# A change to a kernel

A Trainium2 kernel in raw Bass for eight cores. Each change is traced through the code before it is run; then its result is given, and at the end why.

## The kernel

This version passes the check below. Parts that the changes do not touch are left out, as marked.

~~~python
import numpy as np
import concourse.bass as bass
from concourse import mybir
ALU = mybir.AluOpType
ACT = mybir.ActivationFunctionType
F32 = mybir.dt.float32
F32R = mybir.dt.float32r
BF16 = mybir.dt.bfloat16
AX_X = mybir.AxisListType.X
CORES = 8
P = 128
D = 512
KT = D // P
# ... lines 14 to 17 left out
TT = OWN // P
HALO = 2
CH = 512
PRE = (SEQ - OWN) // CH
ROWS = PRE * CH + HALO + OWN
HEADS = 16
DH = 64
CD = 384
CT = CD // P
# ... lines 27 to 32 left out
INNER = 2048
IT = INNER // P
NI = INNER // D
# ... lines 36 to 41 left out
FLOOR = 1e-5
# ... lines 43 to 45 left out
CHUNKS = len(N)
# ... lines 47 to 53 left out
SPLITS = [KT * s for s in SHARES]
SPLIT0 = [sum(SPLITS[:c]) for c in range(CHUNKS + 1)]
WKV_PRE, WKV_OWN = 8, 13
RING = 5
RAW = 2
PANEL = KT * D
# ... lines 60 to 62 left out
class Chain:
    def __init__(self, eng, sem):
        self.eng, self.sem, self.k = eng, sem, 0
    def mark(self, ins):
        self.k += 1
        ins.then_inc(self.sem, 1)
        return self.k
    def settle(self, back=0):
        if self.k - back > 0:
            self.eng.wait_ge(self.sem, self.k - back)
def wait(eng, sem, value):
    if value > 0:
        eng.wait_ge(sem, value)
def build_program(nc, t):
# ... lines 77 to 79 left out
    def fixed(name, shape, dt=F32, at=None):
        size = int(np.prod(shape[1:])) * (2 if dt == BF16 else 4)
        size = (size + 31) // 32 * 32
        if at is None:
            at = place["at"]
            place["at"] = at + size
        at = (at + 31) // 32 * 32
        return nc.alloc_sbuf_tensor_at(name, list(shape), dt, offset=at).ap(), at + size
# ... lines 88 to 116 left out
    sums = small("sums", [P, 3, 5])
    mean = small("mean", [P, 3, 3])
# ... lines 119 to 122 left out
    SLOT = 2 * PANEL * 4
    w_hi = [fixed(f"w_hi{i}", [P, KT, D], F32R, ring0 + i * SLOT)[0] for i in range(RING)]
    w_lo = [fixed(f"w_lo{i}", [P, KT, D], F32R, ring0 + i * SLOT + PANEL * 4)[0] for i in range(RING)]
# ... lines 126 to 129 left out
    bo, _ = fixed("bo", [P, D], F32, area)
    at = work
    xi0 = at
    xi, at = fixed("tm_xi", [P, 2, KT, D], F32, at)
    hT0 = at
    hT, at = fixed("tm_hT", [P, KT, CH + 1], F32, at)
    mx0 = at
    mx, at = fixed("tm_mx", [P, 2 * KT * CH], F32, at)
    xh0 = at
    x_hi, at = fixed("tm_x_hi", [P, 2 * KT * CH], F32R, at)
    xl0 = at
    x_lo, at = fixed("tm_x_lo", [P, 2 * KT * CH], F32R, at)
    NO, NB = N[PRE], N[PRE + 1]
    ek, at = fixed("tm_ek", [P, 4 * NO], F32, at)
    ekv0 = at
    ekv, at = fixed("tm_ekv", [P, 4 * NO + 8], F32, at)
    ab0 = at
    ab, at = fixed("tm_ab", [P, 8 * NO + 16], F32, at)
    pulse, _ = fixed("tm_pulse", [P, CH], F32, at)
    yA_hi, at = fixed("tm_yA_hi", [P, KT, NO], F32R, at)
    yA_at = at
    yA_lo, at = fixed("tm_yA_lo", [P, KT, NO], F32R, at)
    fade, fade_end = fixed("tm_fade", [P, KT, CH], F32, ab0)
    assert fade_end <= ab0 + (8 * NO + 16) * 4
# ... lines 154 to 156 left out
    den = [den0, xi[:, :, KT - 1, D - NO:D]]
    er = [fixed("tm_er0", [P, 2, NO], F32, xl0 + spare_x)[0], fixed("tm_er1", [P, 2, NO], F32, er_at)[0]]
    yB_hi, yB_at = fixed("tm_yB_hi", [P, KT, NB], F32R, hT0)
    yB_lo, _ = fixed("tm_yB_lo", [P, KT, NB], F32R, yB_at)
# ... lines 161 to 169 stand in the diff
    k_hi, k_lo = [None, None], [None, None]
    k_lo[0], at = fixed("cm_k_lo0", [P, KT, OWN], F32R, at)
    cmx_hi, at = fixed("cm_x_hi", [P, KT, OWN], F32R, at)
    cmx_lo, at = fixed("cm_x_lo", [P, KT, OWN], F32R, at)
# ... lines 174 to 178 left out
    kb_hi, at = fixed("xa_kb_hi", [P, PAIRS, 2, KEYS], F32R, kv0)
    kb_lo, at = fixed("xa_kb_lo", [P, PAIRS, 2, KEYS], F32R, at)
    CMX = 2 * KT
    cm_hT, mx_at = fixed("cm_hT", [P, KT, OWN + 1], F32, at)
    cm_mx, mx_end = fixed("cm_mx", [P, CMX, HALF], F32, mx_at)
# ... lines 184 to 189 stand in the diff
    xx0 = at
    xa_hi, at = fixed("xa_x_hi", [P, KT, OWN], F32R, xx0)
    xa_lo, at = fixed("xa_x_lo", [P, KT, OWN], F32R, at)
    q_hi, at = fixed("xa_q_hi", [P, PAIRS, OWN], F32R, at)
    q_lo, at = fixed("xa_q_lo", [P, PAIRS, OWN], F32R, at)
    assert at <= kv0, (at, kv0)
    at = work
    ff_xl, at = fixed("ff_xl", [P, TT, D], F32, at)
    xq, at = fixed("ff_xq", [P, TT, D], BF16, at)
    xqT, at = fixed("ff_xqT", [P, KT, OWN], BF16, at)
    S, at = fixed("ff_S", [P, 2, D], F32, at)
    G, at = fixed("ff_G", [P, 2, INNER], F32, at)
    hq, at = fixed("ff_hq", [P, 2, INNER], BF16, at)
    hT2, at = fixed("ff_hT", [P, IT, P], BF16, at)
# ... lines 204 to 209 left out
    K, V, R, O, KEY0, CK, REC, KEY1, VAL0, KEY2, VAL1, KEY3, VAL2, VAL3, CV, Q0, Q1, O0, O1 = range(19)
# ... lines 211 to 238 left out
    wg, _ = fixed("ff_wg", [P, KT, INNER], BF16, ring0 + ff_slot[0] * SLOT)
    wu, _ = fixed("ff_wu", [P, KT, INNER], BF16, ring0 + ff_slot[1] * SLOT)
    wd, _ = fixed("ff_wd", [P, IT, D], BF16, ring0 + ff_slot[2] * SLOT)
# ... lines 242 to 245 left out
    ctx_k, _ = fixed("xa_ctx_k", [P, CT, HEADS * DH], F32, ring0 + (CK % RING) * SLOT)
    ctx_v, _ = fixed("xa_ctx_v", [P, CT, HEADS * DH], F32, ring0 + (CV % RING) * SLOT)
# ... lines 248 to 254 left out
    vec_in, real_in, bo_in, cT_in = sem("vec_in"), sem("real_in"), sem("bo_in"), sem("cT_in")
# ... lines 256 to 261 left out
    hi_done, lo_done = sem("hi_done"), sem("lo_done")
    mag_done, total_done, mean_done = sem("mag_done"), sem("total_done"), sem("mean_done")
    sums_done, mean_link = sem("sums_done"), sem("mean_link")
# ... lines 265 to 271 left out
    xn_done, hp_done, T_done = sem("xn_done"), sem("hp_done"), sem("T_done")
    hT_done, shift_done, part_done, mx_done = sem("hT_done"), sem("shift_done"), sem("part_done"), sem("mx_done")
    xhi_done, xlo_done = sem("xhi_done"), sem("xlo_done")
    k_done, v_done, r_done = sem("k_done"), sem("v_done"), sem("r_done")
# ... lines 276 to 278 left out
    out_done, res_done = sem("out_done"), sem("res_done")
    cm_stats, cm_scales, cm_hp_done = sem("cm_stats"), sem("cm_scales"), sem("cm_hp_done")
    base_done, cm_T_done, cm_hT_done = sem("base_done"), sem("cm_T_done"), sem("cm_hT_done")
    cm_halo_T_done, cm_shift_done = sem("cm_halo_T_done"), sem("cm_shift_done")
    cm_part_done, cm_mx_done = sem("cm_part_done"), sem("cm_mx_done")
    cm_xhi_done, cm_xlo_done = sem("cm_xhi_done"), sem("cm_xlo_done")
    part_val_done = sem("part_val_done")
    key_done, relu_done, sq_done = sem("key_done"), sem("relu_done"), sem("sq_done")
    khi_done, klo_done = sem("khi_done"), sem("klo_done")
    rec_done, gate_done = sem("rec_done"), sem("gate_done")
    val_done, gv_done, x1_done = sem("val_done"), sem("gv_done"), sem("x1_done")
    kv_zeroed, ctx_done, kv_hi_done, kv_done = sem("kv_zeroed"), sem("ctx_done"), sem("kv_hi_done"), sem("kv_done")
# ... lines 291 to 310 left out
    LNW, DECAY, FIRST, MIXES = 0, 1, 2, 3
# ... lines 312 to 318 left out
    pK = [bank(2), bank(3)]
# ... lines 320 to 331 left out
    pMean = bank(6)
# ... lines 333 to 339 left out
    pU = [bank(4), bank(3)]
    ff_pT = [bank(i).bitcast(BF16).rearrange("p (a n) -> p a n", n=P) for i in (5, 6)]
# ... lines 342 to 348 stand in the diff
        return x[:, o:o + n]
    def mx_part(c, n):
        return mx[:, n * N[c]:(n + 1) * N[c]]
# ... lines 352 to 360 left out
    with nc.Block() as block:
        @block.sync
        def _(sp):
            x = t["x"]
            def load_x(c):
                s = c % 2
                wait(sp, T_done, KT * (c - 1))
                r0 = START[c]
                if c == 0:
                    for i in range(KT):
                        sp.dma_start(xi[:, s, i, :], x[r0 + i * P:r0 + (i + 1) * P, :]).then_inc(x0_in[i], 16)
# ... lines 372 to 374 left out
                elif c == PRE:
                    sp.dma_start(xi[:, s, 0, :], x[r0:r0 + P, :]).then_inc(x_in[s], 16)
# ... lines 377 to 381 left out
            def load_raw(i):
                kind, n = stream[i]
                if i >= RAW:
                    k0, n0 = stream[i - RAW]
                    if k0 == "w":
                        sp.wait_ge(lo_done, place_in_order[n0] + 1)
                    elif k0 == "m":
                        sp.wait_ge(mag_done, n0 + 1)
                    else:
                        sp.wait_ge(quant_done, n0 + 1)
                src = source[n] if kind == "w" else ff_panel(n)
                sp.dma_start(raw[i % RAW][:, :, :], src).then_inc(raw_in[i % RAW], 16)
            sp.dma_start(vec[:, :, :], t["vectors"]).then_inc(vec_in, 16)
# ... lines 395 to 398 left out
            sp.dma_start(real[:, :], t["real"]).then_inc(real_in, 16)
# ... lines 400 to 406 left out
            sp.dma_start(cT[:, :, :], t["ctx_T"].rearrange("(k p) n -> p k n", p=P)).then_inc(cT_in, 16)
            early = raw_at[("w", KEY1)]
            for i in range(6, early + 1):
# ... lines 410 to 422 stand in the diff
                load_raw(i)
            for tt in range(TT):
                sp.wait_ge(y2_done, tt + 1)
                sp.dma_start(t["out"][tt * P:(tt + 1) * P, :], xt[:, 1 + tt, :]).then_inc(stored, 16)
            sp.wait_ge(stored, 16 * TT)
        @block.gpsimd
        def _(pool):
# ... lines 430 to 466 left out
            def tm_layernorm(c):
                link.settle()
                for i, tile in enumerate(TILES[c]):
                    g.tensor_scalar(xt[:, tile - FIRST_OWN_TILE, :], xi[:, c % 2, i, :], sc[:, 0, tile:tile + 1],
                                    sc[:, 1, tile:tile + 1], ALU.mult, ALU.add).then_inc(xn_done, 1)
            def tm_numerators(c, h):
                pool.wait_ge(wkv, wkv_before(c, h) + WKV_OWN - 3)
                y = num[c - PRE][:, 2 * h:2 * h + 2, 0:N[c]]
                g.tensor_tensor(y, y, ab_of(c)[:, :, 0, 0:N[c]], ALU.add).then_inc(num_done, 1)
# ... lines 476 to 507 left out
            cm_link = Chain(pool, cm_scales)
            def cm_token_scales(a, b):
# ... lines 510 to 513 left out
                cm_link.mark(g.tensor_tensor(s0, var, eps[:, 1, a:b], ALU.add))
                cm_link.settle()
                cm_link.mark(g.tensor_tensor(s1, s1, s0, ALU.add))
                cm_link.settle()
                cm_link.mark(g.tensor_tensor(s0, s1, half[:, a:b], ALU.pow))
            for a, b in CM_GROUPS:
                cm_token_scales(a, b)
# ... lines 521 to 533 stand in the diff
                    s = [ln_sc[:, which, i, a:b] for i in range(4)]
                    pool.wait_ge(stat, 2 * b)
                    chain.mark(g.tensor_tensor(s[2], var, eps[:, 0, a:b], ALU.add))
                    chain.mark(g.tensor_tensor(s[3], zero[:, a:b], m, ALU.subtract))
                    chain.settle()
                    chain.mark(g.tensor_tensor(s[0], s[2], half[:, a:b], ALU.pow))
                    chain.settle()
                    chain.mark(g.tensor_tensor(s[1], s[3], s[0], ALU.mult))
            def quantised(i):
                j = raw_at[("f", i)]
                if i < 2 * NI:
                    pool.wait_ge(*panel_used[FF_AFTER[i // NI]])
# ... lines 546 to 548 left out
                g.tensor_scalar(ff_dest(i), raw[j % RAW][:, :, :], 1.0, -MAGIC, ALU.mult,
                                ALU.add).then_inc(quant_done, 1)
            layernorm_scales(0, LN_GROUPS, xa_stats, Chain(pool, xa_scales))
            quantised(0)
            pool.wait_ge(bo_in, 16)
            pool.wait_ge(xa_norm_done, TT)
            for tt in range(TT):
                g.tensor_tensor(xt[:, 1 + tt, :], xt[:, 1 + tt, :], bo[:, :], ALU.add).then_inc(bo_done, 1)
# ... lines 557 to 568 left out
            def round_x(tt):
                pool.wait_ge(xround, tt + 1)
                g.tensor_scalar(xq[:, tt, :], ff_xl[:, tt, :], 1.0, -MAGIC, ALU.mult, ALU.add).then_inc(xq_done, 1)
# ... lines 572 to 576 left out
            for tt in range(TT):
# ... lines 578 to 580 left out
                for n in range(2 if tt < TT - 1 else 1):
                    pool.wait_ge(hround, 2 * tt + n + 1)
                    wait(pool, hT_ready, 2 * (tt - 2) + n + 1)
                    hs_ = slice(n * INNER // 2, (n + 1) * INNER // 2)
                    g.tensor_scalar(hq[:, tt % 2, hs_], G[:, tt % 2, hs_], 1.0, -MAGIC, ALU.mult,
                                    ALU.add).then_inc(hq_done, 1)
        @block.scalar
        def _(act):
# ... lines 589 to 593 left out
            def weight_high(n):
                i = raw_at[("w", n)]
                act.wait_ge(raw_in[i % RAW], 16 * (i // RAW + 1))
                if n >= RING:
                    act.wait_ge(*panel_used[n - RING])
                s.activation(w_hi[n % RING][:, :, :], raw[i % RAW][:, :, :], ACT.Copy).then_inc(hi_done, 1)
# ... lines 600 to 607 stand in the diff
                                 scale=sc[:, 2, tile:tile + 1]).then_inc(hp_done, 1)
            def tm_transposed(c):
                n = N[c]
                if c:
                    act.wait_ge(mx_done, SPLIT0[c])
                    s.activation(hT[:, :, 0], hT[:, :, N[c - 1]], ACT.Copy).then_inc(shift_done, 1)
                    act.wait_ge(shift_done, c)
                    act.wait_ge(xlo_done, SPLIT0[c])
# ... lines 616 to 619 left out
                for k in range(KT):
                    act.wait_ge(T_done, KT * c + k + 1)
# ... lines 622 to 627 stand in the diff
                             scale=gain[:, i, k:k + 1]).then_inc(part_done, 1)
# ... lines 629 to 647 stand in the diff
                if m % 2 == 0 and c:
                    act.wait_ge(wkv, wkv_before(c - 1, h) + WKV_PRE if c < PRE else wkv_before(PRE, 0) if c == PRE else
                                wkv_before(c - 1, h) + WKV_OWN)
                s.activation(ek_pair(c, h)[:, m % 2, :], pK[m % 2][:, 0:n], ACT.Exp).then_inc(ek_done, 1)
                if c >= PRE:
                    s.activation(ekt[h][:, m % 2, 0:n], pK[m % 2][:, 0:n], ACT.Exp,
                                 bias=vec[:, FIRST, m:m + 1]).then_inc(ekt_done, 1)
            def tm_receptance(c, m):
                if c >= PRE:
                    act.wait_ge(r_done, KT * (c - PRE) + m + 1)
                    s.activation(er[m // 2][:, m % 2, 0:N[c]], pR[m % 2][:, 0:N[c]], ACT.Exp,
                                 scale=-1.0).then_inc(er_done, 1)
            def magnitudes(i):
# ... lines 661 to 663 left out
                s.activation(w, w, ACT.Abs, accum_out=sums[:, i // NI, i % NI:i % NI + 1]).then_inc(mag_done, 1)
            def tm_y_high(c, h):
                for m in range(2):
# ... lines 667 to 676 stand in the diff
            tm_normalise(1)
            weights = iter([R, O, KEY0])
            mags = iter(range(MAGS_TM))
            for c in range(PRE):
                if c:
                    tm_highs(c, 1)
# ... lines 683 to 686 left out
                tm_normalise(c + 2)
# ... lines 688 to 730 left out
            def cm_part(half_, n):
                i = 2 * KT * half_ + n
                wait(act, cm_xlo_done, i - CMX + 1)
                s.activation(cm_mx[:, n, :], cm_pT[half_][n % KT], ACT.Copy,
                             scale=gain[:, 3 + n // KT, n % KT:n % KT + 1]).then_inc(cm_part_done, 1)
            def cm_high(half_, n):
                act.wait_ge(cm_mx_done, 2 * KT * half_ + n + 1)
                dest = cmx_hi if n < KT else k_hi[1]
                s.activation(dest[:, n % KT, half_ * HALF:(half_ + 1) * HALF], cm_mx[:, n, :],
                             ACT.Copy).then_inc(cm_xhi_done, 1)
            def cm_transposed(half_):
                o = 1 + half_ * HALF
                for n in range(KT + 2):
                    if n < KT:
                        act.wait_ge(cm_T_done, KT * half_ + n // 2 * 2 + 2)
# ... lines 746 to 750 left out
            def kv_high(part):
                act.wait_ge(kv_zeroed, 2 * part + 2)
                for b in range(2):
                    act.wait_ge(ctx_done, 2 * part + b + 1)
                    for hi, _, src in context_blocks(part, b, ctx_banks[part][b], kb_hi, kb_lo, vb_hi, vb_lo):
                        s.activation(hi, src, ACT.Copy).then_inc(kv_hi_done, 1)
            def cm_k_high(j):
# ... lines 758 to 763 left out
                s.activation(k_hi[m // KT % 2][:, m % KT, cols], r, ACT.Copy).then_inc(khi_done, 1)
# ... lines 765 to 777 left out
            for n in range(KT, 2 * KT):
                cm_high(1, n)
# ... lines 780 to 786 stand in the diff
                if tt == 1:
                    kv_high(0)
# ... lines 789 to 794 left out
            for gi, (a, b) in enumerate(LN_GROUPS):
                act.wait_ge(xa_scales, 4 * (gi + 1))
                for tt in range(a, b):
                    s.activation(xa_xl[:, tt, :], xt[:, 1 + tt, :], ACT.Identity, bias=ln_sc[:, 0, 1, tt:tt + 1],
                                 scale=ln_sc[:, 0, 0, tt:tt + 1]).then_inc(xa_norm_done, 1)
            for k in range(KT):
                act.wait_ge(xa_T_done, k + 1)
                s.activation(xa_hi[:, k, :], xa_pT[k], ACT.Copy).then_inc(xa_hi_done, 1)
            weight_high(O1)
            kv_high(1)
            def q_high(i):
                act.wait_ge(q_done, i + 1)
                s.activation(q_hi[:, i, :], pQ[i % 2], ACT.Copy, scale=SCALE).then_inc(qhi_done, 1)
            def exponentials(u):
# ... lines 809 to 811 left out
                for h in range(GH):
                    ins = s.activation(E[:, u % SLOTS, h, :], pS[u % 4][:, h, :], ACT.Exp,
                                       bias=nm[:, u % SLOTS, h:h + 1], accum_out=sm[:, u % SLOTS, h:h + 1])
                ins.then_inc(exp_done, 1)
            def p_high(u):
                gq, tt = u // TT, u % TT
                act.wait_ge(pT_done, u + 1)
                if u == 0:
                    act.wait_ge(*panel_used[Q1])
                if tt == 0:
                    wait(act, pv_done, 2 * (gq - 1))
                s.activation(p_hi[gq % 2][:, :, tt * P:(tt + 1) * P], pP[u % 2], ACT.Copy).then_inc(phi_done, 1)
            def o_high(i):
                act.wait_ge(pv_done, i + 1)
                s.activation(q_hi[:, i, :], pW[i % 2], ACT.Copy).then_inc(ohi_done, 1)
            def raise_late(i):
# ... lines 828 to 830 left out
                act.wait_ge(mean_done, 1)
                s.activation(w, w, ACT.Identity, bias=magic[:, :],
                             scale=mean[:, i // NI, 1:2]).then_inc(late_up, 1)
# ... lines 834 to 863 left out
            def silu(tt, n):
                i = NI * tt + n
                act.wait_ge(g_done, i + 1)
                wait(act, prod_done, i - 1)
# ... lines 868 to 874 left out
            def take_h(tt):
                for n in range(2 if tt < TT - 1 else 1):
                    act.wait_ge(hT_ready, 2 * tt + n + 1)
                    if n == 0:
                        wait(act, down_done, tt)
                    s.activation(hT2[:, n * IT // 2:(n + 1) * IT // 2, :], pH[n], ACT.Copy).then_inc(hT2_done, 1)
# ... lines 881 to 892 left out
        def _(dve):
# ... lines 894 to 901 left out
            v.tensor_scalar(rest[:, 0:3, :], vec[:, MIXES:MIXES + 3, :], -1.0, 1.0, ALU.mult,
                            ALU.add).then_inc(tables_done, 1)
            v.tensor_scalar(rest[:, 3:5, :], vec[:, MIXES2:MIXES2 + 2, :], -1.0, 1.0, ALU.mult,
                            ALU.add).then_inc(tables_done, 1)
            stat = Chain(dve, stats)
            def tm_statistics(c):
                stat.settle()
                if c:
                    dve.wait_ge(x_in[c % 2], [0, 16, 16, 48, 32][c])
                for i in range(len(TILES[c])):
# ... lines 912 to 917 stand in the diff
                assert stat.k == stats_after(c)
            def weight_low(n):
                i = raw_at[("w", n)]
                dve.wait_ge(hi_done, place_in_order[n] + 1)
                v.tensor_tensor(w_lo[n % RING][:, :, :], raw[i % RAW][:, :, :],
                                w_hi[n % RING][:, :, :].bitcast(F32), ALU.subtract).then_inc(lo_done, 1)
            def tm_mix(c, parts):
                wait(dve, shift_done, c)
                for n in parts:
                    i, k = n // KT, n % KT
                    dve.wait_ge(part_done, SPLIT0[c] + n + 1)
                    a = mx_part(c, n)
                    v.scalar_tensor_tensor(out=a, in0=hT[:, k, 0:N[c]], scalar=rest[:, i, k:k + 1], in1=a,
                                           op0=ALU.mult, op1=ALU.add).then_inc(mx_done, 1)
            def tm_lows(c, i):
                for n in range(i * KT, i * KT + KT):
                    dve.wait_ge(xhi_done, SPLIT0[c] + n + 1)
                    xh, xl = (x_part(b, c, i, n % KT) for b in (x_hi, x_lo))
                    v.tensor_tensor(xl, mx_part(c, n), xh.bitcast(F32), ALU.subtract).then_inc(xlo_done, 1)
            steps = Chain(dve, wkv)
            def tm_fade(m):
                dve.wait_ge(ew_done, 1)
                dve.wait_ge(pulse_done, 2)
                decay = ew[:, m:m + 1].broadcast_to([P, CH])
                v.tensor_tensor_scan(fade[:, m, ::-1], decay, pulse[:, :], 0.0, ALU.mult,
                                     ALU.add).then_inc(fade_done, 1)
# ... lines 944 to 947 left out
            def tm_state(c, h):
# ... lines 949 to 967 left out
                dve.wait_ge(v_done, g)
# ... lines 969 to 976 left out
            def tm_recurrence(c, h):
# ... lines 978 to 987 left out
                wait(dve, num_done, pairs)
# ... lines 989 to 997 left out
                dve.wait_ge(v_done, g)
# ... lines 999 to 1012 left out
                wait(dve, y_done, 2 * (pairs - 1))
                steps.mark(v.scalar_tensor_tensor(out=dn, in0=et, scalar=1e-8, in1=state[:, :, 1, 0:n],
                                                  op0=ALU.add, op1=ALU.add))
                dve.wait_ge(er_done, g - KT * PRE)
                steps.settle()
                steps.mark(v.scalar_tensor_tensor(out=dn, in0=er[h][:, :, 0:n], scalar=1.0, in1=dn,
                                                  op0=ALU.add, op1=ALU.mult))
                steps.mark(v.tensor_scalar(carry[:, ms, :], state[:, :, :, n], real[:, c + 1:c + 2], None, ALU.mult))
            def tm_reciprocals(c, h):
                dve.wait_ge(wkv, wkv_before(c, h) + WKV_OWN - 1)
                for m in range(2):
                    dn = den[h][:, m, 0:N[c]]
                    v.reciprocal(dn, dn).then_inc(recip_y, 1)
            def tm_residual(j):
                dve.wait_ge(out_done, j + 1)
# ... lines 1028 to 1038 stand in the diff
            tm_mix(0, range(KT))
            tm_lows(0, 0)
            tm_statistics(1)
            weight_low(V)
            tm_mix(0, range(KT, SPLITS[0]))
# ... lines 1044 to 1054 stand in the diff
            tm_lows(1, 0)
            weight_low(next(weights))
            for c in range(1, PRE):
# ... lines 1058 to 1062 left out
                weight_low(next(weights))
# ... lines 1064 to 1097 left out
            def cm_low(half_, n):
# ... lines 1099 to 1101 left out
                v.tensor_tensor(lo[:, n % KT, cols], cm_mx[:, n, :], hi[:, n % KT, cols].bitcast(F32),
                                ALU.subtract).then_inc(cm_xlo_done, 1)
            def cm_mix(half_, n):
# ... lines 1105 to 1108 left out
                v.scalar_tensor_tensor(out=a, in0=cm_hT[:, k, o:o + HALF], scalar=rest[:, 3 + n // KT, k:k + 1], in1=a,
                                       op0=ALU.mult, op1=ALU.add).then_inc(cm_mx_done, 1)
            def kv_low(part):
                for b in range(2):
                    dve.wait_ge(kv_hi_done, 4 * part + 2 * b + 2)
                    for hi, lo, src in context_blocks(part, b, ctx_banks[part][b], kb_hi, kb_lo, vb_hi, vb_lo):
                        v.tensor_tensor(lo, src, hi.bitcast(F32), ALU.subtract).then_inc(kv_done, 1)
            def cm_relu(j):
                dve.wait_ge(key_done, j + 1)
                m, cols, r = key_block(j, rl)
                if j >= KT:
                    dve.wait_ge(klo_done, j - 3 if j < 2 * KT else j - 1)
# ... lines 1121 to 1123 left out
            def cm_k_low(j):
# ... lines 1125 to 1127 left out
                v.tensor_tensor(k_lo[i][:, m % KT, cols], r, k_hi[i][:, m % KT, cols].bitcast(F32),
                                ALU.subtract).then_inc(klo_done, 1)
# ... lines 1130 to 1143 left out
            weight_low(KEY1)
# ... lines 1145 to 1150 left out
            for j in range(KT, 2 * KT):
                cm_relu(j)
                if j == KT + 1:
                    weight_low(VAL0)
# ... lines 1155 to 1164 stand in the diff
                        weight_low(n)
                if m % KT:
# ... lines 1167 to 1183 stand in the diff
                    chain.mark(v.bn_stats(st[:, tt, :], xt[:, 1 + tt, :]))
                chain.settle()
                for tt in tiles:
# ... lines 1187 to 1193 stand in the diff
                dve.wait_ge(base_done, tt + 1)
                dve.wait_ge(gv_done, tt + 1)
                v.tensor_tensor(xt[:, 1 + tt, :], xt[:, 1 + tt, :], cm_acc[tt], ALU.add).then_inc(x1_done, 1)
                for a, b in LN_GROUPS:
# ... lines 1198 to 1200 left out
            def quantise_up(i):
                j = raw_at[("f", i)]
                w = raw[j % RAW][:, :, :]
                dve.wait_ge(raw_in[j % RAW], 16 * (j // RAW + 1))
                dve.wait_ge(mean_done, 1)
                v.tensor_scalar(w, w, mean[:, i // NI, 1:2], MAGIC, ALU.mult, ALU.add).then_inc(up_done, 1)
            def quantise_clamp(i):
                w = raw[raw_at[("f", i)] % RAW][:, :, :]
                if i < 2 * NI:
                    dve.wait_ge(up_done, i + 1)
# ... lines 1211 to 1218 stand in the diff
                                ALU.subtract).then_inc(xa_lo_done, 1)
            weight_low(O1)
# ... lines 1221 to 1225 left out
            def reciprocals(u):
                dve.wait_ge(exp_done, u + 1)
                v.reciprocal(sm[:, u % SLOTS, :], sm[:, u % SLOTS, :]).then_inc(recip_done, 1)
# ... lines 1229 to 1238 left out
            def maxima(u):
# ... lines 1240 to 1242 left out
                v.tensor_reduce(nm[:, u % SLOTS, :], pS[u % 4], AX_X, ALU.max, negate=True).then_inc(max_done, 1)
            mlink.settle()
            for i in range(PAIRS):
                q_low(i)
# ... lines 1247 to 1254 stand in the diff
                    maxima(u + 1)
                if 1 <= u <= UNITS:
# ... lines 1257 to 1259 left out
                if u in FFQ_STEPS:
                    quantise_up(FFQ_EARLY + FFQ_STEPS.index(u))
                if u - 1 in FFQ_STEPS:
                    quantise_clamp(FFQ_EARLY + FFQ_STEPS.index(u - 1))
                if u in SPLIT:
                    o_low(SPLIT[u])
                if u - 1 in LATE_STEPS:
                    quantise_clamp(2 * NI + LATE_STEPS.index(u - 1))
            xchain = Chain(dve, xscale)
            ff_stat = Chain(dve, ff_stats)
            def residual(tt):
                dve.wait_ge(xo_done, tt + 1)
                dve.wait_ge(bo_done, tt + 1)
                v.tensor_tensor(xt[:, 1 + tt, :], xt[:, 1 + tt, :], xa_out[tt], ALU.add).then_inc(x2_done, 1)
# ... lines 1274 to 1300 left out
            def product(tt, n):
# ... lines 1302 to 1304 left out
                if n == 0:
                    wait(dve, hq_done, 2 * (tt - 1))
# ... lines 1307 to 1309 left out
            def magnitude(tt, n):
                dve.wait_ge(prod_done, NI * tt + n + 1)
# ... lines 1312 to 1326 left out
            def last_half():
# ... lines 1328 to 1333 left out
                v.tensor_scalar(hq[:, tt % 2, half_cols], h, 1.0, -MAGIC, ALU.mult, ALU.add).then_inc(last_hq, 1)
# ... lines 1335 to 1338 left out
            def mlp_residual(tt):
                dve.wait_ge(down_done, tt + 1)
                r = xt[:, 1 + tt, :]
                v.scalar_tensor_tensor(out=r, in0=pD, scalar=hs[:, tt % 2, 3:4], in1=r,
                                       op0=ALU.mult, op1=ALU.add).then_inc(y2_done, 1)
# ... lines 1344 to 1365 left out
        def _(pe):
            mm = nc.tensor.matmul
            transpose = nc.tensor.transpose
            pe.wait_ge(ident_done, 3)
            def tm_transposes(c):
                tiles = TILES[c]
                pe.wait_ge(hp_done, tiles[-1] + 1)
                wait(pe, part_done, SPLIT0[c])
# ... lines 1374 to 1381 left out
            def tm_project(c, m, i, out, signal):
                cols = slice(m * P, (m + 1) * P)
                xh, xl = ([x_part(b, c, i, k) for k in range(KT)] for b in (x_hi, x_lo))
                for k in range(KT):
                    if m == 0:
                        pe.wait_ge(xhi_done, SPLIT0[c] + i * KT + k + 1)
                    mm(out[:, 0:N[c]], w_hi[i][:, k, cols], xh[k], start=k == 0, stop=False)
                    mm(out[:, 0:N[c]], w_lo[i][:, k, cols], xh[k], start=False, stop=False)
                for k in range(KT):
                    if m == 0:
# ... lines 1392 to 1401 stand in the diff
            def tm_values(c, m):
                g = KT * c + m
                if g == 0:
                    pe.wait_ge(lo_done, V + 1)
# ... lines 1406 to 1408 left out
                tm_project(c, m, 1, pV[:, m % 2, :], v_done)
            def tm_receptance(c, m):
                if c == PRE and m == 0:
                    pe.wait_ge(lo_done, R + 1)
                    pe.wait_ge(part_done, SPLIT0[PRE + 1])
                wait(pe, er_done, KT * (c - PRE) + m - 1)
                tm_project(c, m, 2, pR[m % 2], r_done)
            def tm_output(j, ks):
# ... lines 1417 to 1421 left out
                for k in ks:
                    pe.wait_ge(ylo_done, KT * (c - PRE) + k + 1)
                    for i, (a, w) in enumerate(((yh, w_hi[O]), (yl, w_hi[O]), (yh, w_lo[O]))):
                        ins = mm(pOut[j], a[:, k, o:o + P], w[:, k, :], start=k == 0 and i == 0,
                                 stop=k == KT - 1 and i == 2)
                if ks[-1] == KT - 1:
# ... lines 1428 to 1435 stand in the diff
                tm_values(c, 1)
                if c == 0:
# ... lines 1438 to 1441 left out
                tm_keys(c, 2)
                tm_keys(c, 3)
# ... lines 1444 to 1448 left out
            pe.wait_ge(lo_done, O + 1)
            pe.wait_ge(er_done, 2 * KT)
            pe.wait_ge(part_done, SPLIT0[CHUNKS])
# ... lines 1452 to 1468 left out
            def cm_transposes(half_):
                for k in range(KT):
# ... lines 1471 to 1473 left out
                    ins.then_inc(cm_T_done, 1)
            def cm_key_hi(wh, wl, j, k):
                m, tokens, _ = key_block(j, rl)
# ... lines 1477 to 1479 left out
            def cm_key_lo(wh, j, k):
                m, tokens, _ = key_block(j, rl)
                cols = slice(m % KT * P, (m % KT + 1) * P)
                return mm(cm_psum(j), wh[:, k, cols], cmx_lo[:, k, tokens], start=False, stop=k == KT - 1)
            def cm_first_keys(half_, m0):
                pe.wait_ge(lo_done, place_in_order[KEY0] + 1)
# ... lines 1486 to 1702 left out
            def transpose_h(tt):
                for n in range(2):
# ... lines 1705 to 1709 left out
                    wait(pe, hT2_done, 2 * tt + n - 1)
# ... lines 1711 to 1714 left out
            def down(tt):
                wait(pe, y2_done, tt)
                pe.wait_ge(x2_done, 3)
                pe.wait_ge(quant_done, 3 * NI)
# ... lines 1719 to 1743 left out
        at = j // 2 % 2 * HALF
# ... lines 1745 to 1748 left out
def context_blocks(part, b, bank, kb_hi, kb_lo, vb_hi, vb_lo):
    blocks = []
    pairs = slice(4 * b, 4 * b + 4)
    for h in range(2):
# ... lines 1753 to 1756 left out
        else:
            src = bank.rearrange("p (m n) -> p m n", n=P)[:, :, rows]
            blocks.append((vb_hi[:, pairs, h, rows], vb_lo[:, pairs, h, rows], src))
    return blocks
SLOTS = 6
LAG = 4
# ... lines 1763 to 1770 stand in the diff
X_AFTER = [(0, 1), (1, NI - 1), (2, 0)]
H_AFTER = [NI - 2] * (TT - 1) + [NI - 1]
XSC = 6
def kernel(**inputs):
    import concourse.bacc as bacc
# ... lines 1776 to 1802 left out
    for core in range(CORES):
        b, q = divmod(core, PER_SEQ)
        rows = np.zeros((ROWS, D), x.dtype)
        end = (q + 1) * OWN
        rows[max(0, ROWS - end):] = x[b, max(0, end - ROWS):end]
# ... lines 1808 to 1814 stand in the diff
    t["out"] = nc.dram_tensor("out", (OWN, D), F32, kind="ExternalOutput").ap()
    build_program(nc, t)
    res = run_bass_kernel_spmd(nc, in_maps, core_ids=list(range(CORES))).results
    parts = [res[c]["out"] for c in range(CORES)]
    return np.concatenate(parts, axis=0).reshape(SEQS, SEQ, D)
~~~

## The check

Each version is built for the chip and then run in the instruction-level simulator with its race detector on. The run must end, and the outputs must be finite and agree with the reference within bounds. A version can fail by a data race, a semaphore race, a deadlock, NaN or inf, wrong values, a read of memory that it has not written, or a refusal by the build. The simulator fills memory that was never written with NaN and refuses most reads of bytes that still belong to an earlier tile. The race detector takes semaphore waits and drains, with what follows from them, as order. Queue order serves between TensorE's matmuls and transposes, except in the row-tile case below; on another engine it does not order a compute instruction's write after an earlier compute instruction's read, whatever the distance. It also counts as data races, when nothing orders them, two engines on one PSUM bank and 32-partition quadrant, reads included; two matmuls from different row tiles of one tiling mode into one bank and quadrant; and two Pool instructions in which different Q7 cores both read or both write the same 16 partitions, the cores being counted from each operand's start partition. A wait on an engine's compute instruction covers its earlier compute instructions. Most reads of SBUF or PSUM bytes last written under another tensor's name are refused, padding included.

## Change 1, to the kernel above

~~~diff
--- before.py
+++ after.py
@@ -161,9 +161,9 @@
     y_hi, y_lo = [yA_hi, yB_hi], [yA_lo, yB_lo]
     num = [fixed("tm_numA", [P, KT, NO], F32, yA_at)[0], fixed("tm_numB", [P, KT, NB], F32, yB_at)[0]]
     assert at <= nc.sbuf_usable_end, (at, nc.sbuf_usable_end)
+    tm_end = at
     at = work
     cm_hp, _ = fixed("cm_hp", [P, 5, D], F32, at)
-    x_own, _ = fixed("x_own", [P, TT, D], F32, at)
     gate, _ = fixed("cm_gate", [P, TT, D], F32, at)
     rl, at = fixed("cm_rl", [P, 2, OWN], F32, at + 5 * D * 4)
     at = max(at, hT0)
@@ -184,6 +184,9 @@
     assert mx_end <= nc.sbuf_usable_end
     vb_hi, at = fixed("xa_vb_hi", [P, PAIRS, 2, P], F32R, at)
     vb_lo, kv_end = fixed("xa_vb_lo", [P, PAIRS, 2, P], F32R, at)
+    spare = max(tm_end, kv_end)
+    x_own, x_own_end = fixed("x_own", [P, TT, D], F32, spare)
+    assert x_own_end <= nc.sbuf_usable_end
     at = work
     xa_xl, _ = fixed("xa_xl", [P, TT, D], F32, at)
     E, at = fixed("xa_E", [P, SLOTS, GH, KEYS], F32, at)
@@ -342,7 +345,7 @@
     pH = [bank(i).bitcast(BF16).rearrange("p (a n) -> p a n", n=P) for i in (5, 6)]
     pD = bank(2)
     CM_GROUPS = [(0, 3), (3, 4), (4, 5)]
-    LN_GROUPS = [(0, 3), (3, 4)]
+    LN_GROUPS = [(0, 2), (2, 3), (3, 4)]
     def x_part(x, c, i, k):
         n = N[c]
         o = [k * n, KT * CH + k * n, (KT + k) * n if k < KT - 1 else KT * CH + KT * n][i]
@@ -410,13 +413,13 @@
                 load_raw(i)
             sp.wait_ge(*panel_used[CK - RING])
             sp.dma_start(ctx_k[:, :, :], t["w_k"].rearrange("(k p) n -> p k n", p=P)).then_inc(ck_in, 16)
-            sp.wait_ge(cm_T_done, 2 * KT)
             r0 = PRE * CH + HALO
             sp.dma_start(x_own[:, :, :], x[r0:r0 + OWN, :].rearrange("(t p) f -> p t f", p=P)).then_inc(own_in, 16)
-            sp.dma_start(bo[:, :], t["bias"]).then_inc(bo_in, 16)
             last = raw_at[("w", VAL3)]
             for i in range(early + 1, last + 1):
                 load_raw(i)
+            sp.wait_ge(cm_T_done, 2 * KT)
+            sp.dma_start(bo[:, :], t["bias"]).then_inc(bo_in, 16)
             sp.wait_ge(*panel_used[CV - RING])
             sp.dma_start(ctx_v[:, :, :], t["w_v"].rearrange("(k p) n -> p k n", p=P)).then_inc(cv_in, 16)
             for i in range(last + 1, len(stream)):
@@ -521,13 +524,14 @@
             pool.wait_ge(out_done, OUTS)
             for b in (kb_hi, kb_lo):
                 g.memset(b[:, :, :, :].bitcast(F32), 0.0).then_inc(kv_zeroed, 1)
+            pool.wait_ge(cm_xlo_done, 4 * KT)
+            for b in (vb_hi, vb_lo):
+                g.memset(b[:, :, :, :].bitcast(F32), 0.0).then_inc(kv_zeroed, 1)
             pool.wait_ge(own_in, 16)
+            pool.wait_ge(klo_done, 3 * KT)
             for tt in range(TT):
                 pool.wait_ge(cm_hp_done, tt + 2)
                 g.tensor_tensor(xt[:, 1 + tt, :], xt[:, 1 + tt, :], x_own[:, tt, :], ALU.add).then_inc(base_done, 1)
-            pool.wait_ge(cm_xlo_done, 4 * KT)
-            for b in (vb_hi, vb_lo):
-                g.memset(b[:, :, :, :].bitcast(F32), 0.0).then_inc(kv_zeroed, 1)
             def layernorm_scales(which, groups, stat, chain):
                 for a, b in groups:
                     m, var = ln_mv[:, which, a:b, 0], ln_mv[:, which, a:b, 1]
@@ -600,8 +604,6 @@
             def tm_normalise(c):
                 act.wait_ge(scale_done, c + 1)
                 for i, tile in enumerate(TILES[c]):
-                    if c == 0 and i % 2:
-                        continue
                     if c >= PRE:
                         act.wait_ge(xn_done, tile - FIRST_OWN_TILE + 1)
                     s.activation(xi[:, c % 2, i, :], xi[:, c % 2, i, :], ACT.Identity, bias=sc[:, 3, tile:tile + 1],
@@ -622,6 +624,8 @@
                     s.activation(hT[:, k, 1:n + 1], tm_pT(c, k), ACT.Copy,
                                  scale=vec[:, LNW, k:k + 1]).then_inc(hT_done, 1)
                     tm_part(c, k)
+                    if c == 0 and k:
+                        tm_high(c, 0, k - 1)
             def tm_part(c, n):
                 i, k = n // KT, n % KT
                 s.activation(mx_part(c, n), tm_pT(c, k), ACT.Copy,
@@ -629,19 +633,20 @@
             def tm_parts(c):
                 for n in range(KT, SPLITS[c]):
                     tm_part(c, n)
+            def tm_high(c, i, k):
+                n = i * KT + k
+                act.wait_ge(mx_done, SPLIT0[c] + n + 1)
+                if k == 0:
+                    if i < 2:
+                        wait(act, [k_done, v_done][i], KT * c)
+                    elif c == PRE:
+                        act.wait_ge(v_done, KT * c)
+                    else:
+                        act.wait_ge(r_done, KT * (c - PRE))
+                s.activation(x_part(x_hi, c, i, k), mx_part(c, n), ACT.Copy).then_inc(xhi_done, 1)
             def tm_highs(c, i):
-                done = [k_done, v_done, r_done][i]
                 for k in range(KT):
-                    n = i * KT + k
-                    act.wait_ge(mx_done, SPLIT0[c] + n + 1)
-                    if k == 0:
-                        if i < 2:
-                            wait(act, done, KT * c)
-                        elif c == PRE:
-                            act.wait_ge(v_done, KT * c)
-                        else:
-                            act.wait_ge(r_done, KT * (c - PRE))
-                    s.activation(x_part(x_hi, c, i, k), mx_part(c, n), ACT.Copy).then_inc(xhi_done, 1)
+                    tm_high(c, i, k)
             def tm_exponentials(c, m):
                 n, h = N[c], m // 2
                 act.wait_ge(k_done, KT * c + m + 1)
@@ -667,10 +672,9 @@
                     k = 2 * h + m
                     act.wait_ge(y_done, KT * (c - PRE) + k + 1)
                     s.activation(y_hi[c - PRE][:, k, 0:N[c]], num[c - PRE][:, k, 0:N[c]], ACT.Copy).then_inc(yhi_done, 1)
-            tm_normalise(0)
             weight_high(K)
             tm_transposed(0)
-            tm_highs(0, 0)
+            tm_high(0, 0, KT - 1)
             weight_high(V)
             tm_parts(0)
             tm_highs(0, 1)
@@ -780,7 +784,7 @@
             weight_high(VAL0)
             for j in range(KT, 2 * KT):
                 cm_k_high(j)
-            act.wait_ge(base_done, TT)
+            act.wait_ge(cm_T_done, 2 * KT)
             for tt in range(TT):
                 act.wait_ge(rec_done, tt + 1)
                 s.activation(gate[:, tt, :], cm_pR[tt], ACT.Sigmoid).then_inc(gate_done, 1)
@@ -912,6 +916,9 @@
                     if c == 0:
                         dve.wait_ge(x0_in[i], 16)
                     stat.mark(v.bn_stats(st[:, i, :], xi[:, c % 2, i, :]))
+                    if c == 0 and i == 0:
+                        for m in range(3):
+                            tm_fade(m)
                 stat.settle()
                 for i, tile in enumerate(TILES[c]):
                     stat.mark(v.bn_aggr(mv[:, tile, :], st[:, i, :]))
@@ -1028,11 +1035,10 @@
                 dve.wait_ge(xn_done, j + 1)
                 v.tensor_tensor(xt[:, j, :], pOut[j], xt[:, j, :], ALU.add).then_inc(res_done, 1)
             tm_statistics(0)
-            tm_fade(0)
             dve.wait_ge(setup, 2)
             dve.wait_ge(tables_done, 4)
             dve.wait_ge(scale_done, 1)
-            for i in range(1, KT, 2):
+            for i in range(KT):
                 v.tensor_scalar(xi[:, 0, i, :], xi[:, 0, i, :], sc[:, 2, i:i + 1], sc[:, 3, i:i + 1], ALU.mult,
                                 ALU.add).then_inc(hp_done, 1)
             weight_low(K)
@@ -1044,11 +1050,9 @@
             tm_lows(0, 1)
             dve.wait_ge(real_in, 16)
             weights = iter([R, O, KEY0])
-            tm_fade(1)
             tm_chunk_decay(0)
             tm_statistics(2)
             tm_recurrence(0, 0)
-            tm_fade(2)
             tm_fade(3)
             tm_chunk_decay(1)
             tm_mix(1, range(SPLITS[1]))
@@ -1155,10 +1159,10 @@
                 if j > KT:
                     cm_k_low(j - 1)
             cm_k_low(2 * KT - 1)
-            kv_low(0)
             for m in range(KT, IT):
                 cm_relu(m + KT)
-                if m == KT:
+                if m == KT + 1:
+                    kv_low(0)
                     weight_low(KEY2)
                 for kind, n in AFTER_KEY[m - 1 - KT] if m > KT else ():
                     if kind == "w":
@@ -1167,17 +1171,6 @@
                     cm_k_low(m + KT - 1)
                 if m % KT == KT - 1:
                     cm_k_low(m + KT)
-            for n in range(3):
-                dve.wait_ge(mag_done, NI * (n + 1))
-                v.tensor_reduce(sums[:, n, 4:5], sums[:, n, 0:4], AX_X, ALU.add).then_inc(sums_done, 1)
-            mlink = Chain(dve, mean_link)
-            weight_low(Q1)
-            dve.wait_ge(total_done, 3)
-            mlink.mark(v.tensor_scalar(mean[:, :, 0], pMean[:, 0:3], 1.0 / (D * INNER), FLOOR, ALU.mult, ALU.max))
-            mlink.settle()
-            mlink.mark(v.tensor_scalar(mean[:, :, 2], mean[:, :, 0], 1.0 / 127.0, None, ALU.mult))
-            v.reciprocal(mean[:, :, 1], mean[:, :, 0]).then_inc(mean_done, 1)
-            weight_low(O0)
             def ln_statistics(which, tiles, chain):
                 chain.settle()
                 for tt in tiles:
@@ -1187,7 +1180,19 @@
                     chain.mark(v.bn_aggr(ln_mv[:, which, tt, :], st[:, tt, :]))
             xa_stat = Chain(dve, xa_stats)
             cm_stat.settle()
+            for n in range(3):
+                dve.wait_ge(mag_done, NI * (n + 1))
+                v.tensor_reduce(sums[:, n, 4:5], sums[:, n, 0:4], AX_X, ALU.add).then_inc(sums_done, 1)
+            weight_low(Q1)
+            mlink = Chain(dve, mean_link)
             for tt in range(TT):
+                if tt == 2:
+                    dve.wait_ge(total_done, 3)
+                    mlink.mark(v.tensor_scalar(mean[:, :, 0], pMean[:, 0:3], 1.0 / (D * INNER), FLOOR, ALU.mult,
+                                               ALU.max))
+                    mlink.settle()
+                    mlink.mark(v.tensor_scalar(mean[:, :, 2], mean[:, :, 0], 1.0 / 127.0, None, ALU.mult))
+                    v.reciprocal(mean[:, :, 1], mean[:, :, 0]).then_inc(mean_done, 1)
                 dve.wait_ge(val_done, tt + 1)
                 dve.wait_ge(gate_done, tt + 1)
                 v.tensor_tensor(cm_acc[tt], gate[:, tt, :], cm_acc[tt], ALU.mult).then_inc(gv_done, 1)
@@ -1211,8 +1216,7 @@
                 else:
                     dve.wait_ge(late_up, i - 2 * NI + 1)
                 v.tensor_scalar(w, w, MAGIC - 1.0, MAGIC + 1.0, ALU.max, ALU.min).then_inc(clamp_done, 1)
-            quantise_up(0)
-            quantise_clamp(0)
+            weight_low(O0)
             for k in range(KT):
                 dve.wait_ge(xa_hi_done, k + 1)
                 v.tensor_tensor(xa_lo[:, k, :], xa_pT[k], xa_hi[:, k, :].bitcast(F32),
@@ -1247,8 +1251,8 @@
                 if i == 0:
                     kv_low(1)
                 if i in FFQ_QUERIES:
-                    quantise_up(FFQ_QUERIES.index(i) + 1)
-                    quantise_clamp(FFQ_QUERIES.index(i) + 1)
+                    quantise_up(FFQ_QUERIES.index(i))
+                    quantise_clamp(FFQ_QUERIES.index(i))
             maxima(0)
             for u in range(STEPS + 1):
                 if u + 1 < UNITS:
@@ -1392,10 +1396,22 @@
                         pe.wait_ge(xlo_done, SPLIT0[c] + i * KT + k + 1)
                     ins = mm(out[:, 0:N[c]], w_hi[i][:, k, cols], xl[k], start=False, stop=k == KT - 1)
                 ins.then_inc(signal, 1)
+            def tm_first_keys():
+                pe.wait_ge(lo_done, K + 1)
+                xh, xl = ([x_part(b, 0, 0, k) for k in range(KT)] for b in (x_hi, x_lo))
+                for k in range(KT):
+                    pe.wait_ge(xhi_done, k + 1)
+                    for m in range(2):
+                        for w in (w_hi[K], w_lo[K]):
+                            mm(pK[m], w[:, k, m * P:(m + 1) * P], xh[k], start=k == 0 and w is w_hi[K], stop=False)
+                for m in range(2):
+                    for k in range(KT):
+                        if m == 0:
+                            pe.wait_ge(xlo_done, k + 1)
+                        ins = mm(pK[m], w_hi[K][:, k, m * P:(m + 1) * P], xl[k], start=False, stop=k == KT - 1)
+                    ins.then_inc(k_done, 1)
             def tm_keys(c, m):
                 g = KT * c + m
-                if g == 0:
-                    pe.wait_ge(lo_done, K + 1)
                 wait(pe, ek_done, g - 1)
                 wait(pe, ekt_done, g - KT * PRE - 1)
                 tm_project(c, m, 0, pK[m % 2], k_done)
@@ -1428,8 +1444,11 @@
                     ins.then_inc(out_done, 1)
             tm_transposes(0)
             for c in range(CHUNKS):
-                tm_keys(c, 0)
-                tm_keys(c, 1)
+                if c == 0:
+                    tm_first_keys()
+                else:
+                    tm_keys(c, 0)
+                    tm_keys(c, 1)
                 if 0 < c < CHUNKS - 1:
                     tm_transposes(c + 1)
                 tm_values(c, 0)
@@ -1763,8 +1782,8 @@
 STEPS = UNITS + LAG + 3
 WEIGHTED = {TT * (i // 2 + 1) + LAG + 1 + i % 2: i for i in range(PAIRS)}
 SPLIT = {u + (2 if i < PAIRS - 2 else 1): i for u, i in WEIGHTED.items()}
-FFQ_QUERIES = [2, 3, 5]
-FFQ_EARLY = 1 + len(FFQ_QUERIES)
+FFQ_QUERIES = [1, 3, 5, 6]
+FFQ_EARLY = len(FFQ_QUERIES)
 FFQ_STEPS = [2, 6, 10, 13]
 assert FFQ_EARLY + len(FFQ_STEPS) == 2 * NI
 LATE_STEPS = [UNITS + LAG, UNITS + LAG + 1]
@@ -1808,7 +1827,7 @@
         real = np.array([1.0 if START[c] >= ROWS - end else 0.0 for c in range(CHUNKS)] + [1.0], np.float32)
         in_maps.append({**shared, "x": rows, "real": np.ascontiguousarray(np.broadcast_to(real, (P, CHUNKS + 1))),
                         "ctx_T": np.ascontiguousarray(context[b].T)})
-    nc = bacc.Bacc("TRN2", target_bir_lowering=False, num_devices=CORES)
+    nc = bacc.Bacc("TRN2", target_bir_lowering=False, num_devices=CORES, dynamic_dma_scratch_size=1024)
     in_maps = [{f"in_{n}": a for n, a in m.items()} for m in in_maps]
     t = {n[3:]: nc.dram_tensor(n, a.shape, mybir.dt.from_np(a.dtype), kind="ExternalInput").ap()
          for n, a in in_maps[0].items()}
~~~

### Trace

1. Hunks in order.
 - `x_own` leaves `work` for `spare = max(tm_end, kv_end)`.
 - `LN_GROUPS` goes from two to three groups.
 - SP: the `x_own` DMA drops its `cm_T_done` wait, and `bo` moves after the raws up to VAL3.
 - Pool: the `vb` memsets come before `base`, which gains `klo_done >= 3*KT`.
 - ACT: chunk 0 normalise goes, `tm_high` interleaves in `tm_transposed(0)`, and the gate waits on `cm_T_done`.
 - DVE: `tm_fade(0..2)` moves into `tm_statistics(0)` and DVE normalises all four tiles. `kv_low(0)`, the mean, Q1, O0 and quantise(0) move.
 - PE: `tm_first_keys`.
 - Host: `FFQ_QUERIES`, and the DMA scratch is set to 1024.

2. Space. `x_own` is [P,4,512] fp32 = 8192 bytes. Both `tm_end` and `mx_end` lay under the old limit, and `kv_end` is below `mx_end`. The Trainium skill (SBUF) gives a 16 KiB scratch per partition; cutting it to 1024 bytes frees 15360, more than 8192 plus alignment. The assert holds. Every printed DMA is on SP; lines 430 to 466 of Pool are left out.

3. Does `x_own` overlap `cm_mx`? `cm_hT` is 4*513*4 = 8208, rounded to 8224, and `cm_mx` is 8*256*4 = 8192. So `mx_end` is 16416 past the end of `kb_lo`, while `kv_end` is only 16384 past it. `mx_end` exceeds `kv_end` by 32 bytes, and `spare` does not name `mx_end`. If `kv_end` were the maximum, the early DMA would hit the last eight floats of `cm_mx`. So `tm_end` matters.

4. From `work`, tm takes 16384 + 8224 + 3*16384 = 73760. NO looks like 258 (halo 2 plus 256); the fade assert needs at least 254. `ek` 4128, `ekv` 4160, `ab` 8320 and two yA of 4128 make 98624. The cm side is 16384 + three printed tiles at 24576. Three more k tiles appear to make 65536, then kb 16384 (KEYS taken as 128), then 16416: 98336. That is 288 bytes below `tm_end`. Lines 174 to 178 are left out, but the likely layout keeps `x_own` clear of `cm_mx`.

5. Gate. It shares bytes with `cm_hp` at `work`. The gate's ACT write now waits `cm_T_done` 8, the last PE reads of `cm_hp`, and `rec_done` comes later still. `x_own` is no longer there, so dropping `base_done` loses nothing; x1 still waits `base_done` itself.

6. Pool. Can `klo_done >= 12` deadlock? Entries 9 to 12 come from m = 4 to 7 on DVE. Those need `kv_high(0)`, which needs `kv_zeroed` 2, issued by Pool before this wait. The ACT gate no longer needs `base_done`, and that breaks the possible ring gate → base → klo → kv_low → kv_high → gate. The vb memsets keep `cm_xlo_done` 16.

7. `kv_low(0)` now follows `cm_relu(9)`, which waits `key_done` 10 and `klo_done` 8; `cm_k_low(7)` has given 8. Would PE hold key 8 or 9 for `kv_done`? The bank map of `cm_psum` and the PE waits are left out; nothing printed makes that ring.

8. SP. Raws up to VAL3 depend on `lo_done` or `mag_done`, neither of them behind `bo_in`. `bo` keeps its `cm_T_done` wait.

9. Chunk 0 start. DVE gives `hp_done` four increments (i = 0..3) where ACT and DVE gave two each; PE waits 4. `sc` is covered by `scale_done`, and the in-place write to `xi` follows `stat.settle()`. ACT reaches `tm_normalise(1)` only after `T_done` waits, so its increments cannot meet PE's wait for 4.

10. Fades. Inside i = 0 of the statistics, DVE waits `ew_done` 1 and `pulse_done` 2. If Pool made `pulse` only after chunk 0's scales, a ring would form; those lines are left out. The order 0,1,2,3 of `fade_done` stays, and `stat.k` is unaffected.

11. `tm_transposed(0)`: k = 1 runs `tm_high(0,0,0)` waiting `mx_done` 1. DVE mixes n = 0 after `part_done` 1 and after `weight_low(K)`, whose `hi_done` came earlier on ACT. k = 3 runs high 2, then high 3 follows the loop. Four `xhi_done` increments as before.

12. PE may now write `pK` (banks 2, 3) after `xhi_done` 1, while ACT still reads `tm_pT(0,2)` and `(0,3)`. Same banks? `tm_parts(0)` reads `tm_pT(0,k)` for n >= KT after the chunk 0 highs, and already in the passing order the keys could run beside it with no wait on `part_done`. A shared bank would have been a conflict there, so the banks differ.

13. `tm_first_keys`: k = 0 starts each bank once with `w_hi`; `w_lo` and k = 1..3 accumulate. For m = 0 the lows wait `xlo_done` 1..4, m = 1 follows, and each group gives one `k_done`. Two separate banks, so the Trainium skill's rule on two groups in one zero region (PSUM) is not touched. `pK[m]` whole is 512 columns, equal to N[0].

14. Layer norm groups. `stat` counts after groups are 4, 6, 8, equal to 2*b; ACT waits 4, 8, 12 on `xa_scales`. `xa_xl[tt]` lies over `gate[tt]`, tile for tile. Group (0,2) needs stats of x1 for tiles 0 and 1, after their gate reads. Tiles 2 and 3 are untouched by it.

15. Mean. At tt = 2 DVE waits `total_done` 3; the sums were issued before the loop, and nothing printed makes PE wait for gv of tile 2 before the total. `mlink.settle()` precedes both readers of `mean[:, :, 0]`. Whether PE reuses bank 6 on an early gv or x1 count is left out.

16. Quantise. Indices 0..3 run at queries 1, 3, 5, 6; then 4..7 in STEPS: 4+4 = 2*NI = 8. Pool's `quantised(0)` now waits longer; `bo_done` stands behind it, read later by `residual`. `weight_low(O1)` precedes quantise(0). It rings only if O1 lies two raw places or more behind f0, and the stream order is left out; O0, f0, O1 is free.

17. Weighing. No printed line gives a fault. The riskiest new access is the early `x_own` DMA beside `cm_mx`, closed by `spare = max(tm_end, kv_end)` with `tm_end` likely 288 bytes above `mx_end`. Next come the hidden pulse, bank and stream orders. The forecast is a pass.

Verdict before the run: it passes the check (chance of passing: 73 in 100).

### Result

The version passed the check.

## Why change 1 passed

A near version failed with a data race:

~~~text
RaceCondition: Single-core race (core 0)
READ(xt_93) without proper synchronization with prior op WRITE(bo_94) that updates bo_in to 16, but this READ only waited on bo_in >= 0. The prior op is SDMA packets on HWDGE queue of SP (qSPDynamicHW) engines 0,1,2,3,4,5,6,7,8,9,10,11,12,13,14,15 (#27 on engine 0).
Prior Instruction I-199 :  SP DMACopy out=[dt.float32@bo_94_set:[[512, 128], [1, 512]]] in=[dt.float32@in_bias_set:[[512, 128], [1, 512]]] queue=qSPDynamicHW mode=Copy oob_is_err=True cce_op=AluOpType.bypass single_packet=False ant_dge_precooked=True  update:S[bo_in]+=16
[cut]
~~~

From that version to this one:

~~~diff
--- before.py
+++ after.py
@@ -416,8 +416,9 @@
             r0 = PRE * CH + HALO
             sp.dma_start(x_own[:, :, :], x[r0:r0 + OWN, :].rearrange("(t p) f -> p t f", p=P)).then_inc(own_in, 16)
-            sp.dma_start(bo[:, :], t["bias"]).then_inc(bo_in, 16)
             last = raw_at[("w", VAL3)]
             for i in range(early + 1, last + 1):
                 load_raw(i)
+            sp.wait_ge(cm_T_done, 2 * KT)
+            sp.dma_start(bo[:, :], t["bias"]).then_inc(bo_in, 16)
             sp.wait_ge(*panel_used[CV - RING])
             sp.dma_start(ctx_v[:, :, :], t["w_v"].rearrange("(k p) n -> p k n", p=P)).then_inc(cv_in, 16)
~~~

The easiest place to break is the overlay of `bo` on space of `xt`. `bo` is placed at `area`, and the near version's message pairs a READ of `xt_93` with an earlier WRITE of `bo_94`, so the two names share bytes. The later code uses `xt[:, 1 + tt, :]`, so the shared part is likely halo tile 0. The reading instruction is cut from the message.

The change moves `x_own` to `spare`, away from `work`, and its DMA then needs no `cm_T_done` wait. In the near version the `bo` DMA stood right behind it, also without that wait. Bias rows could land while `xt` still had a reader, and that reader had waited only for `bo_in >= 0`. I-199 is this DMA.

This version issues `sp.wait_ge(cm_T_done, 2 * KT)`, that is 8, directly before the `bo` copy. Both halves have then been transposed from `cm_hp`, so the `xt` reads that produced `cm_hp` likely lie behind the wait; those producer lines are left out. The passing kernel had the same wait, placed before both copies. The rule is the check's: only semaphore waits and drains order a DMA write against another engine's read.

On a chip. No chip run of this version is shown, and a pass in the simulator leaves that open.

The trace in hindsight. The forecast was right. Step 1 lists the move of `bo`, and only step 8 speaks of the wait that decides: "`bo` keeps its `cm_T_done` wait". The trace does not say that `bo` lies over `xt`, and its last step names the `x_own` placement as the riskiest access, so the real risk was closed by fact but not by reason.



Recounted: 16416 against 16384, 98624 against 98336, a gap of 288 bytes. Step 4 rests on guessed sizes and left-out tiles. Steps 7, 10, 15 and 16 leave the PE waits, `pulse`, bank 6 and stream order open. The pass settles those as no fault in the simulator, though not the exact layout.

To carry over. When a buffer moves and its DMA loses a wait, check each other DMA that stood behind the same wait: find whose bytes its destination overlays, and keep the wait for that one if the old tile still has readers.
